# A change to a kernel

A Trainium2 kernel in raw Bass. Each change is traced through the code before it is run; then its result is given, and at the end why.

## The inputs

From the reference program:

~~~python
kernel_name = 'mk_sandwich_d1_jaxref_r8_9dc564'
~~~

The reference program's inputs, by name, type and shape:

~~~text
L0_attn_x: float32 [8, 256, 128]
L0_attn_W_qkv: float32 [128, 384]
L0_attn_b_qkv: float32 [384]
L0_attn_W_out: float32 [128, 128]
L0_attn_b_out: float32 [128]
L0_attn_rel_bias: float32 [257, 16]
L0_ffn_w1_w: float32 [512, 128]
L0_ffn_w1_s: float32 [512]
L0_ffn_w2_w: float32 [512, 128]
L0_ffn_w2_s: float32 [512]
L0_ffn_h1_w: float32 [512, 512]
L0_ffn_h1_s: float32 [512]
L0_ffn_h2_w: float32 [512, 512]
L0_ffn_h2_s: float32 [512]
L0_ffn_w3_w: float32 [128, 512]
L0_ffn_w3_s: float32 [128]
~~~

## The kernel

This version passes the check below. Parts that the changes do not touch are left out, as marked.

~~~python
import concourse.bass as bass
from concourse import mybir
from contextlib import ExitStack
F32 = mybir.dt.float32
F32R = mybir.dt.float32r
I32 = mybir.dt.int32
AX = mybir.AxisListType
ALU = mybir.AluOpType
ACT = mybir.ActivationFunctionType
B, S, D = 8, 256, 128
H, DK = 16, 8
HID = 512
P = 128
EPS = 1e-5
TOK = B * S
NT = TOK // P
TPB = S // P
# ... lines 18 to 21 left out
CH = 512
NCH = TOK // CH
TPC = CH // P
BPC = CH // S
NK = HID // P
PAIRS = H // 2
GROUPS = H // 4
HALF = H // 2
PARTS = 4
KROWS = PARTS * DK
VC = DK + 1
PRING = 4
RANGES = 2
RPAIRS = PAIRS // RANGES
W1, W2, W_H1, W_H2, W3 = 0, HID, 2 * HID, 2 * HID + NK * HID, 2 * HID + 2 * NK * HID
WCOLS = W3 + NK * D
# ... lines 38 to 41 left out
UNITS = ((0, 2), (2, 2), (4, 4), (8, 4), (12, 4))
# ... lines 43 to 48 left out
LOW_AT_SLOT = {2 * s + k: 2 * i + k for i, s in enumerate(BY_PE) for k in range(2)}
def windows(ap, start, step, count, width):
    return bass.AP(tensor=ap.tensor, offset=ap.offset + start, ap=[list(ap.ap[0]), [step, count], [1, width]])
def pair_windows(ap, s):
    return bass.AP(tensor=ap.tensor, offset=ap.offset + 2 * s * WIN,
                   ap=[list(ap.ap[0]), [WIN, 2], [P, 2], [1, S]])
def reverse(ap):
    n = ap.shape[-1]
    return bass.AP(tensor=ap.tensor, offset=ap.offset + n - 1, ap=[list(ap.ap[0]), [-1, n]])
# ... lines 58 to 64 stand in the diff
        def sb(name, shape, dt=F32):
            return ctx.enter_context(nc.sbuf_tensor(name, shape, dt))
        def sem(name):
            return ctx.enter_context(nc.semaphore(name))
        ident = sb("ident", [P, P])
        identr = sb("identr", [P, P], F32R)
        wq_sb = sb("wq_sb", [P, D])
        wk_sb = sb("wk_sb", [P, D])
# ... lines 73 to 78 stand in the diff
        stats = sb("stats", [P, TPC, 6])
        mv = sb("mv", [P, NT, 2])
        rstd = sb("rstd", [P, NT])
        mhalf = sb("mhalf", [P, TPC])
        table_loaded = sb("table_loaded", [P, 1])
        xn = sb("xn", [P, TPC, D])
        xT = sb("xT", [P, CH])
        z_parts = sb("z_parts", [P, 2, TOK], F32R)
        w_hi = sb("w_hi", [P, WCOLS], F32R)
        w_lo = sb("w_lo", [P, WCOLS])
        qk_parts = [view[:, 2 * CH * n:2 * CH * (n + 2)].rearrange("p (a i n) -> p a i n", a=2, i=2)
                    for view in (z_parts[:, :, :].rearrange("p a n -> p (a n)"), w_hi) for n in (0, 2)]
        def unit_of_parts(a, u):
            first, tiles = UNITS[u]
            at = first % TPC * P
# ... lines 94 to 99 stand in the diff
        room = sb("room", [P, max(rows_at + 4 * PAIRS * S, 2 * NK * CH * SLOTS)], F32R)
        table_hi = room[:, hi_at:lo_at].rearrange("p (h c) -> p h c", h=H)
        table_lo = room[:, lo_at:rows_at].rearrange("p (h c) -> p h c", h=2 * len(BY_PE))
        q_rows = room[:, rows_at:rows_at + 2 * PAIRS * S].rearrange("p (a h n) -> p a h n", a=2, h=PAIRS)
        k_rows = room[:, rows_at + 2 * PAIRS * S:rows_at + 4 * PAIRS * S].rearrange(
            "p (a h n) -> p a h n", a=2, h=PAIRS)
        ffn_parts = room[:, 0:2 * NK * CH * SLOTS].rearrange("p (q a k n) -> p q a k n", a=2, q=SLOTS, k=NK)
        vx = sb("vx", [P, NT, H, VC])
        mx = sb("mx", [P, RANGES, TPB, 2, RPAIRS])
        mrow = sb("mrow", [2 * RPAIRS, RANGES, S], F32R)
        zeros = sb("zeros", [2 * PAIRS, S], F32R)
        ones = sb("ones", [2 * PAIRS, S], F32R)
        blank = sb("blank", [P, P], F32R)
        ring = sb("ring", [P, PRING * 4 * S])
        probs = ring[:, :].rearrange("p (a k j n) -> p a k j n", a=PRING, k=2, j=2)
        xT_of = (ring[:, 0:S], ring[:, S:2 * S], ring[:, 4 * S:4 * S + CH], xT[:, :], xT[:, :])
# ... lines 116 to 125 left out
        w3s_sb = sb("w3s_sb", [P, 1])
        act_f = ring[:, 0:2 * NK * CH].rearrange("p (a k n) -> p a k n", a=2, k=NK)
        gate = raw[:, :, :].rearrange("p h c -> p (h c)")[:, 0:2 * CH].rearrange("p (a n) -> p a n", a=2)
        y3T = y_and_z[:, 0:CH]
        w_low_all_0 = xn[:, :, :].rearrange("p t d -> p (t d)")
        x_norm = (xn[:, 0:2, :], xn[:, 2:4, :], y_and_z[:, :].rearrange("p (t d) -> p t d", t=TPC), xn, xn)
        place = [ctx.enter_context(nc.psum_tensor(f"place{i}", [P, 2, 2 * S], F32)) for i in range(3)]
        pv = ctx.enter_context(nc.psum_tensor("pv", [P, 512], F32))
# ... lines 134 to 140 stand in the diff
        Y3_BANK, BACK_BANK = (5, 0), (1, 2)
        def max_tile(i):
            return place[1 + i % 2 if i < PAIRS else i % 3]
# ... lines 144 to 151 stand in the diff
        ident_loaded = sem("ident_loaded")
        qk_w_in = sem("qk_w_in")
        wv_in = sem("wv_in")
        bv_in = sem("bv_in")
        out_w_in = sem("out_w_in")
        raw_in = [sem(f"raw_in{s}") for s in range(PAIRS)]
# ... lines 158 to 160 left out
        blank_set = sem("blank_set")
        bq_scaled = sem("bq_scaled")
# ... lines 163 to 169 stand in the diff
        var_set = sem("var_set")
        rstd_set = sem("rstd_set")
        xn_set = sem("xn_set")
        xnT_ready = sem("xnT_ready")
        xT_set = sem("xT_set")
        q_ready = sem("q_ready")
        k_ready = sem("k_ready")
        v_ready = sem("v_ready")
        qk_hi_set = sem("qk_hi_set")
# ... lines 179 to 185 stand in the diff
        ms_ready = sem("ms_ready")
        ms_read = sem("ms_read")
        mT_ready = sem("mT_ready")
        mrow_set = sem("mrow_set")
# ... lines 190 to 241 left out
            return ffn_parts[:, slot, 0, k, :], ffn_parts[:, slot, 1, k, :]
        LAST = NCH - 1
# ... lines 244 to 254 stand in the diff
        WPIECES = WCOLS // WPIECE
        SPLIT_AT = ((), (0,), (1,), (2, 3), (4, 5, 6, 7), (8, 9, 10), (), ())
        def wait_gate_low(eng, c, k):
            eng.wait_ge((g_lo_pool, g_lo_dve)[k % 2], c * (NK // 2) + k // 2 + 1)
# ... lines 259 to 264 left out
        def wait_max_place(eng, i):
            if 2 <= i < PAIRS:
                eng.wait_ge(ms_read, i - 1)
            elif i == PAIRS:
                eng.wait_ge(ms_read, PAIRS)
            elif i > PAIRS:
# ... lines 271 to 289 stand in the diff
                                  ap=[[1, P], [EXT, 2], [1, WIN]])).then_inc(raw_in[s], 16)
        def send_mrow(eng, b, r):
            eng.wait_ge(mrow_set, b * RANGES + r + 1)
            for half in range(2):
                to = 64 * half + KROWS
                eng.dma_start(q_rows[to:to + 1, b % 2, r * RPAIRS:(r + 1) * RPAIRS, :].bitcast(F32),
                              mrow[half * RPAIRS:(half + 1) * RPAIRS, r, :].bitcast(F32)).then_inc(mrow_in[r], 16)
        @block.sync
        def _(sp):
            xv = x.rearrange("(t p) d -> p t d", p=P)
            def load_x(u):
                first, tiles = UNITS[u]
                sp.dma_start(xs[:, first:first + tiles, :], xv[:, first:first + tiles, :]).then_inc(x_in[u], 16)
            load_x(0)
            sp.dma_start(ident[:, :], ident_in).then_inc(ident_loaded, 16)
            load_x(1)
# ... lines 306 to 318 stand in the diff
                sp.dma_start(bass.AP(tensor=dram.tensor, offset=dram.offset + first * plane,
# ... lines 320 to 342 stand in the diff
                    for rows, dram, second in ((q_rows, q_dram, 0), (k_rows, k_dram, 1)):
                        for n in range(2):
                            to = 64 * half + n * 2 * DK
                            src = bass.AP(tensor=dram.tensor,
                                          offset=n * second * P * TOK + (half * HALF + first) * TOK + b * S,
                                          ap=[[H * TOK, 2 * DK], [TOK, pairs], [1, S]])
                            sp.dma_start(rows[to:to + 2 * DK, b % 2, first:first + pairs, :].bitcast(F32),
                                         src).then_inc(done, 16)
            def load_rows(b, r):
                if b % BPC == 0 and r == 0:
                    sp.wait_ge(parts_out[UNIT_OF[b]], PARTS_OUT)
                for half in range(2):
                    to = 64 * half + KROWS
# ... lines 356 to 373 stand in the diff
            matrices = ((W1, w1), (W2, w2), (W_H1, h1), (W_H2, h2), (W3, w3))
            for b in range(B):
                if b > 0:
                    send_mrow(sp, b, 1)
                if b == 1:
                    for dst, src in ((hs[:, 0, :], s1), (hs[:, 1, :], s2), (hs[:, 2, :], h1s), (hs[:, 3, :], h2s),
                                     (w3s_sb[:, :], w3s)):
                        sp.dma_start(dst, src).then_inc(scales_in, 16)
                if 1 <= b <= len(matrices):
                    at, src = matrices[b - 1]
                    sp.dma_start(w_lo[:, at:at + src.shape[-1]], src).then_inc(ffn_w_in[b - 1], 16)
                if b + 2 < B:
                    sp.wait_ge(st_ready, b * PAIRS + RPAIRS)
                    load_rows(b + 2, 0)
                if b == 0:
                    for dst, src in ((wo_sb[:, :], wo), (bo_bc[:, :], bo.broadcast_to((P, D)))):
                        sp.dma_start(dst, src).then_inc(out_w_in, 16)
# ... lines 391 to 395 left out
                if b + 2 < B:
                    sp.wait_ge(st_ready, b * PAIRS + PAIRS)
                    load_rows(b + 2, 1)
            ov = out.rearrange("(t p) d -> p t d", p=P)
            for c in range(NCH + 1):
                first, tiles = (c * TPC, TPC) if c < LAST else (LAST * TPC + (c - LAST) * TPB, TPB)
                sp.wait_ge(out_set, c + 1)
                sp.dma_start(ov[:, first:first + tiles, :], xs[:, first:first + tiles, :]).then_inc(out_done, 16)
            sp.wait_ge(out_done, (NCH + 1) * 16)
        @block.gpsimd
        def _(pool):
# ... lines 407 to 412 stand in the diff
                pool.wait_ge(var_set, n)
                nc.gpsimd.tensor_tensor(rstd[:, at:at + width], mv[:, at:at + width, 1], mhalf[:, 0:width],
                                        ALU.pow).then_inc(rstd_set, 1)
            def x_inv_std(u):
                inv_std(u + 1, UNITS[u][1], UNITS[u][0])
            def table_high(s):
                pool.wait_ge(raw_in[s], 16)
# ... lines 420 to 435 stand in the diff
                if piece * WPIECE < 4 * CH:
                    pool.wait_ge(parts_out[3], PARTS_OUT)
                elif piece * WPIECE < 8 * CH:
                    pool.wait_ge(parts_out[4], PARTS_OUT)
# ... lines 440 to 445 left out
                nc.gpsimd.tensor_copy(w_hi[:, cols], w_lo[:, cols]).then_inc(w_hi_set, 1)
# ... lines 447 to 452 left out
                if last:
                    pool.wait_ge(v_ready, NU)
                is_0 = xT[:, :] if last else w_hi[:, WCOLS - WPIECE:WCOLS]
                nc.gpsimd.tensor_scalar(is_0, w_lo[:, cols], 0.0, None, ALU.is_equal).then_inc(w_low_is_0_set, 1)
                pool.wait_ge(w_low_is_0_set, piece + 1)
                nc.gpsimd.tensor_tensor(w_low_all_0, w_low_all_0, is_0 if last else is_0.bitcast(F32),
                                        ALU.mult).then_inc(w_low_all_0_set, 1)
# ... lines 460 to 484 left out
        def _(dve):
            nc.vector.memset(blank[:, :].bitcast(F32), 0.0).then_inc(blank_set, 1)
# ... lines 487 to 500 left out
            def x_moments(u):
                first, tiles = UNITS[u]
                dve.wait_ge(x_in[u], 16)
                moments(lambda t: xs[:, first + t, :], tiles, u * 2, first)
            def x_normalize(u):
                first, tiles = UNITS[u]
                dve.wait_ge(rstd_set, u + 1)
                if u >= 3:
                    dve.wait_ge(xnT_ready, 2 if u == 3 else 4)
                for t in range(tiles):
# ... lines 511 to 517 stand in the diff
                    in0=reverse_rows(src) if i == 0 else src, scalar=bq_sb[:, i:i + 1],
                    in1=qk_hi[u][:, i, :].bitcast(F32).rearrange("p (b n) -> p b n", n=S),
                    op0=ALU.add, op1=ALU.subtract).then_inc(qk_lo_set, 1)
            def keep_v(u):
                first, tiles = UNITS[u]
                dve.wait_ge(v_ready, u + 1)
                if u == 0:
                    dve.wait_ge(const_set, 2)
# ... lines 526 to 556 stand in the diff
                    mx[:, s // RPAIRS, :, :, s % RPAIRS].rearrange("p i k -> p k i"),
                    max_tile(b * PAIRS + s)[:, :, :].rearrange("p k (i n) -> p k i n", i=TPB),
                    AX.X, ALU.max, negate=True).then_inc(ms_read, 1)
            def write_bias(i):
                wait_score_place(dve, i)
                nc.vector.tensor_copy(score_tile(i)[:, :, :].rearrange("p k (j n) -> p k j n", j=2),
                                      pair_windows(raw[:, :, :], i % PAIRS)).then_inc(bias_set_dve, 1)
            base = POST_MOMENTS
            def weigh(b, it):
# ... lines 566 to 568 left out
                nc.vector.reciprocal(rsum[:, :], heads[:, :, DK]).then_inc(dve_order, 1)
                dve.wait_ge(dve_order, n)
                nc.vector.tensor_tensor(
                    on[:, it, :].rearrange("p (h d) -> p h d", h=H), heads[:, :, 0:DK],
                    rsum[:, :].rearrange("p (h o) -> p h o", o=1).broadcast_to((P, H, DK)),
                    ALU.mult).then_inc(on_set, 1)
# ... lines 575 to 600 left out
            def z_low(b):
                dve.wait_ge(z_hi_set, b + 1)
                tok = slice(b * S, (b + 1) * S)
                nc.vector.tensor_tensor(z_parts[:, 1, tok], misc[:, 0:S], z_parts[:, 0, tok].bitcast(F32),
# ... lines 605 to 610 stand in the diff
                dve.wait_ge(w_low_top_set, 1)
                nc.vector.tensor_scalar(w_low_top[:, :], w_low_top[:, :], 0.0, None,
# ... lines 613 to 616 left out
            for b in range(B):
                for s in range(PAIRS):
# ... lines 619 to 622 left out
                    if s + 2 in by_dve(b):
                        if b == 0:
                            dve.wait_ge(raw_in[s + 2], 16)
# ... lines 626 to 663 left out
            def gate_product(c, k):
# ... lines 665 to 669 left out
                nc.vector.scalar_tensor_tensor(
                    out=act_f[:, G_HALF[c], k, :], in0=bank[GBANK[k % 2][1]], scalar=hs[:, 1, k:k + 1],
                    in1=gate[:, k % 2, :], op0=ALU.mult, op1=ALU.mult).then_inc(gate_set, 1)
# ... lines 673 to 729 left out
            def end_norm(half):
                n, at = LAST + half, half * TPB
# ... lines 732 to 739 left out
                nc.vector.tensor_tensor(xc, xc, xn[:, at:at + TPB, :], ALU.add).then_inc(out_set, 1)
# ... lines 741 to 754 left out
                end_norm(half)
        @block.scalar
# ... lines 757 to 762 stand in the diff
            nc.scalar.activation(table_loaded[:, :], mhalf[:, 0:1], ACT.Exp)
            def keep_xT(u):
# ... lines 765 to 804 stand in the diff
                    act.wait_ge(pv_ready, b * GROUPS + ((s - PRING) // 2 + 1))
                nc.scalar.activation(probs[:, s % PRING, :, :, :].rearrange("p k j n -> p (k j n)"),
                                     score_tile(b * PAIRS + s)[:, :, :].rearrange("p k n -> p (k n)"),
                                     ACT.Exp).then_inc(exp_done, 1)
            def write_bias(i):
                wait_score_place(act, i)
                nc.scalar.copy(score_tile(i)[:, :, :].rearrange("p k (j n) -> p k j n", j=2),
                               pair_windows(raw[:, :, :], i % PAIRS)).then_inc(bias_set, 1)
            def keep_weighted(b, g):
                act.wait_ge(pv_ready, b * GROUPS + (g + 1))
                nc.scalar.copy(oT[:, b % 2, g, :], reverse(pv[:, 0:S])).then_inc(oT_set, 1)
            def keep_onT(b):
                act.wait_ge(onT_ready, b + 1)
                nc.scalar.copy(onT[:, :], misc[:, 0:S]).then_inc(onT_set, 1)
# ... lines 819 to 825 stand in the diff
                    ahead = b * PAIRS + s + 1
# ... lines 827 to 846 left out
                    if s == 6:
                        if b == 1:
                            keep_xT(4)
                        if b in (2, 3):
# ... lines 851 to 857 stand in the diff
            nc.scalar.activation(table_loaded[:, :], mhalf[:, 0:1], ACT.Silu)
            act.wait_ge(scales_in, 80)
            def gate_silu(c, k):
# ... lines 861 to 864 left out
                nc.scalar.activation(gate[:, k % 2, :], bank[GBANK[k % 2][0]], ACT.Silu,
                                     scale=hs[:, 0, k:k + 1]).then_inc(silu_done, 1)
            def gate_high(c, k):
                act.wait_ge(gate_set, c * NK + (k + 1))
                nc.scalar.copy(parts_of(G_SLOT[c], k)[0], act_f[:, G_HALF[c], k, :]).then_inc(g_hi_act, 1)
            def layer(c, i, outputs=range(NK)):
                ready, done, hi_set, slot, half, at = (
                    (a1_ready, a1_set, a1_hi_set, A1_SLOT, A1_HALF, A1_BANK),
                    (a2_ready, a2_set, a2_hi_set, A2_SLOT, A2_HALF, A2_BANK))[i]
                for k in outputs:
# ... lines 875 to 882 left out
                    nc.scalar.activation(tile, bank[at[c][k]], ACT.Gelu, scale=hs[:, 2 + i, k:k + 1]).then_inc(done, 1)
                    act.wait_ge(done, c * NK + (k + 1))
                    nc.scalar.copy(parts_of(slot[c], k)[0], tile).then_inc(hi_set, 1)
            def keep_y3T(c):
                act.wait_ge(y3_ready, c + 1)
                nc.scalar.mul(y3T[:, :], bank[7], w3s_sb[:, 0:1]).then_inc(y3T_set, 1)
            def keep_y3(c, first=False):
# ... lines 890 to 892 left out
                nc.scalar.copy(xn[:, :, :].rearrange("p t d -> p (t d)"), bank[7]).then_inc(y3_set, 1)
# ... lines 894 to 937 left out
        def _(pe):
            mm = nc.tensor.matmul
            def stream(o, weights, columns, count):
                for _ in range(count):
                    mm(o[:, 0:2 * P], weights[:, :], windows(columns[:, :], 0, 0, 2, P), start=True, stop=True,
                       skip_group_check=True)
# ... lines 944 to 951 stand in the diff
                mm(bank[(QBANK, KBANK)[i][u]][:, 0:UNITS[u][1] * P], w[:, :], xT_of[u], start=True,
# ... lines 953 to 959 stand in the diff
            stream(bank[3], blank, blank, 28)
# ... lines 961 to 999 stand in the diff
                        mm(max_tile(b * PAIRS + s)[:, half, it * S:(it + 1) * S],
# ... lines 1001 to 1010 stand in the diff
                              start=False, stop=True, skip_group_check=True)
                last.then_inc(ms_ready, 1)
            def maxima_T(b, r):
                pe.wait_ge(ms_read, b * PAIRS + RPAIRS * (r + 1))
                for it in range(TPB):
                    last = nc.tensor.transpose(misc[0:2 * RPAIRS, it * P:(it + 1) * P],
                                               mx[:, r, it, :, :].rearrange("p k s -> p (k s)"), ident[:, :])
                last.then_inc(mT_ready, 1)
            def scores(b, s):
                if s % RPAIRS == 0:
                    pe.wait_ge(mrow_in[s // RPAIRS], (b + 1) * MROW_DMAS * 16)
# ... lines 1022 to 1043 left out
            def weighted(b, g):
                pe.wait_ge(exp_done, b * PAIRS + (2 * g + 2))
                if g == 0:
                    pe.wait_ge(v_set, max(UNIT_OF[b] + 1, 3))
# ... lines 1048 to 1068 left out
            def project(b):
                pe.wait_ge(onT_set, b + 1)
                for it in range(TPB):
                    last = mm(misc[:, it * P:(it + 1) * P], onT[:, it * P:(it + 1) * P], wo_sb[:, :],
                              start=True, stop=True)
                last.then_inc(y_ready, 1)
            def norm_T(b):
                pe.wait_ge(z_set, b + 1)
# ... lines 1077 to 1095 stand in the diff
                    scores(b, s)
                    if more:
# ... lines 1098 to 1101 left out
                    if s == 0:
                        if b > 0:
                            weighted(b - 1, GROUPS - 1)
# ... lines 1105 to 1111 stand in the diff
                            weighted(b, s // 2 - 1)
                    if b > 0:
                        if s == 1:
                            pe.wait_ge(mrow_set, b * RANGES + 2)
# ... lines 1116 to 1120 left out
                        if s == 4:
# ... lines 1122 to 1124 left out
                            if not more:
                                pe.wait_ge(y_read, b)
                                pe.wait_ge(w_low_top_set, 2)
                                mm(misc[0:1, 0:P], w_low_top[:, :], ident[:, :], start=True,
                                   stop=True).then_inc(w_low_row, 1)
                    if b == 0:
                        if s == 1:
                            pe.wait_ge(mrow_set, 2)
                            x_T(3)
                        if s == 2:
# ... lines 1135 to 1144 stand in the diff
                        if b == 1:
                            x_T(4)
                        if b == 2:
                            pe.wait_ge(xT_set, 5)
                        if b in (2, 3):
                            q_and_k(4, b - 2)
                        if b == 4:
                            v(4)
                    if s == 5 and more:
                        if b == 0:
                            pe.wait_ge(v_set, 4)
                        else:
                            pe.wait_ge(y_read, b)
                        maxima_T(b + 1, 0)
                    if s == 7 and b > 0 and more:
# ... lines 1160 to 1166 stand in the diff
                            pe.wait_ge(mrow_set, b * RANGES + 3)
                        norm_T(b - 1)
            weighted(B - 1, GROUPS - 1)
            def product(o, weight, x, exact, first=True, last=True):
                hi, lo = x
                w = w_hi[:, weight]
                mm(o, w, hi, start=first, stop=False)
                done = mm(o, w, lo, start=False, stop=last and exact)
# ... lines 1175 to 1180 left out
            def gate(c, k, exact):
# ... lines 1182 to 1187 left out
                product(bank[GBANK[k % 2][1]], columns(W2, 0, k, HID), zc, exact).then_inc(up_ready, 1)
# ... lines 1189 to 1221 left out
            def last_layer3(exact):
                pe.wait_ge(a2_set, 2 * NK + 3)
                def part(half, j):
# ... lines 1225 to 1232 left out
                for half in range(2):
                    part(half, NK - 1).then_inc(last_y3_ready[half], 1)
# ... lines 1235 to 1239 left out
            def last_tokens_back(half):
                pe.wait_ge(a2_set, 2 * NK + 4 + half)
                pe.wait_ge(last_y3T_set[half], 1)
                for t in range(TPB):
                    at = half * S + t * P
# ... lines 1245 to 1306 left out
def kernel(**inputs):
# ... lines 1308 to 1310 left out
    a = {k.removeprefix("L0_"): np.asarray(v) for k, v in inputs.items()}
    w = a["attn_W_qkv"]
    bqkv = a["attn_b_qkv"]
    rel = np.ascontiguousarray(a["attn_rel_bias"].T)[SLOT_HEAD]
    pad = ((0, 0), (P - 1, EXT - REL - (P - 1)))
    col = lambda v: v.reshape(-1, 1)
    by_dim = lambda m: m.reshape(-1, H, DK).transpose(0, 2, 1).reshape(-1, D)
# ... lines 1318 to 1327 stand in the diff
        "h1": weights(a["ffn_h1_w"]), "h1s": tiles(a["ffn_h1_s"]),
        "h2": weights(a["ffn_h2_w"]), "h2s": tiles(a["ffn_h2_s"]),
        "w3": weights(a["ffn_w3_w"]), "w3s": col(a["ffn_w3_s"]),
        "ident_in": np.eye(P, dtype=np.float32),
    }
    arrays = {k: np.ascontiguousarray(v) for k, v in arrays.items()}
    nc = bacc.Bacc("TRN2", target_bir_lowering=False, num_devices=1)
    args = [nc.dram_tensor(k, v.shape, mybir.dt.from_np(v.dtype), kind="ExternalInput").ap() for k, v in arrays.items()]
# ... lines 1336 to 1339 left out
~~~

## The check

Each version is built for the chip and then run in the instruction-level simulator with its race detector on. The run must end, and the outputs must be finite and agree with the reference within bounds. A version can fail by a data race, a semaphore race, a deadlock, NaN or inf, wrong values, a read of memory that it has not written, or a refusal by the build. The simulator fills memory that was never written with NaN and refuses most reads of bytes that still belong to an earlier tile. The race detector takes semaphore waits and drains, with what follows from them, as order. Queue order serves between TensorE's matmuls and transposes, except in the row-tile case below; on another engine it does not order a compute instruction's write after an earlier compute instruction's read, whatever the distance. It also counts as data races, when nothing orders them, two engines on one PSUM bank and 32-partition quadrant, reads included; two matmuls from different row tiles of one tiling mode into one bank and quadrant; and two Pool instructions in which different Q7 cores both read or both write the same 16 partitions, the cores being counted from each operand's start partition. A wait on an engine's compute instruction covers its earlier compute instructions. Most reads of SBUF or PSUM bytes last written under another tensor's name are refused, padding included.

## Change 1, to the kernel above

~~~diff
--- before.py
+++ after.py
@@ -58,7 +58,7 @@
 def reverse_rows(ap):
     (row, m), (_, n) = ap.ap[1], ap.ap[2]
     return bass.AP(tensor=ap.tensor, offset=ap.offset + n - 1, ap=[list(ap.ap[0]), [row, m], [-1, n]])
-def build(nc, x, wq, wk, wv, bqk, bv, wo, bo, ext, w1, s1, w2, s2, h1, h1s, h2, h2s, w3, w3s,
+def build(nc, x, wq, wk, wv, bqk, brows, bv, wo, bo, ext, w1, s1, w2, s2, h1, h1s, h2, h2s, w3, w3s,
           ident_in, out):
     ctx = ExitStack()
     with ctx:
@@ -73,6 +73,9 @@
         wv_sb = sb("wv_sb", [P, D])
         wo_sb = sb("wo_sb", [P, D])
         bq_sb = sb("bq_sb", [P, 2])
+        brows_sb = sb("brows_sb", [P, 2, PAIRS + 1])
+        low_bias = sb("low_bias", [P, 2, PAIRS])
+        minus_ident = sb("minus_ident", [P, P], F32R)
         bv_bc = sb("bv_bc", [P, D])
         bo_bc = sb("bo_bc", [P, D])
         xs = sb("xs", [P, NT, D])
@@ -94,6 +97,8 @@
             return qk_parts[first // TPC][:, a, :, at:at + tiles * P]
         qk_hi = [unit_of_parts(0, u) for u in range(NU)]
         qk_lo = [unit_of_parts(1, u) for u in range(NU)]
+        row_w = w_lo[:, 0:2 * PAIRS * P].rearrange("p (a s n) -> p a s n", a=2, s=PAIRS)
+        taken = [qk_parts[0][:, n, :, 0:S] for n in range(2)]
         raw = sb("raw", [P, H, WIN])
         hi_at, lo_at = 0, H * WIN
         rows_at = lo_at + 2 * len(BY_PE) * WIN
@@ -134,7 +139,8 @@
         misc = ctx.enter_context(nc.psum_tensor("misc", [P, 512], F32))
         bank = [place[0][:, 0, :], place[0][:, 1, :], place[1][:, 0, :], place[1][:, 1, :],
                 place[2][:, 0, :], place[2][:, 1, :], pv[:, :], misc[:, :]]
-        TBANK, QBANK, KBANK, VBANK = (0, 4, 0, 7, 7), (1, 6, 1, 7, 7), (2, 7, 0, 7, 7), (3, 5, 6, 7, 7)
+        TBANK, QBANK, KBANK, VBANK = (7, 7, 6, 7, 7), (None, 5, 6, 7, 7), (None, 4, 7, 7, 7), (6, 6, 6, 7, 7)
+        T_AT, V_AT = (0, S, 0, 0, 0), (0, S, 0, 0, 0)
         GBANK = ((0, 1), (2, 3))
         A1_BANK = ((4, 5, 6, 0), (1, 2, 3, 4), (6, 4, 5, 0), (1, 2, 3, 6))
         A2_BANK = ((5, 6, 0, 1), (2, 3, 4, 5), (4, 5, 0, 1), (2, 3, 6, 4))
@@ -144,8 +150,6 @@
         def score_tile(i):
             return place[i % 3]
         SHARED = PAIRS - 2
-        q_first = nc.dram_tensor("q_first", (PARTS, P, S), F32, kind="Internal").ap()
-        k_first = nc.dram_tensor("k_first", (PARTS, P, S), F32, kind="Internal").ap()
         q_dram = nc.dram_tensor("q_parts", (2, P, TOK), F32, kind="Internal").ap()
         k_dram = nc.dram_tensor("k_parts", (3, P, TOK), F32, kind="Internal").ap()
         x_in = [sem(f"x_in{u}") for u in range(NU)]
@@ -163,7 +167,16 @@
         identr_set = sem("identr_set")
         ones_set = sem("ones_set")
         extra_in = sem("extra_in")
-        table_hi_set = sem("table_hi_set")
+        brows_in = sem("brows_in")
+        brows_scaled = sem("brows_scaled")
+        low_bias_set = sem("low_bias_set")
+        minus_set = sem("minus_set")
+        row_zeros = sem("row_zeros")
+        row_w_set = [sem(f"row_w_set{i}") for i in range(2)]
+        row_ready = sem("row_ready")
+        taken_set = sem("taken_set")
+        row_less = sem("row_less")
+        rows_set = sem("rows_set")
         table_hi_pool = sem("table_hi_pool")
         table_lo_set = sem("table_lo_set")
         dve_order = sem("dve_order")
@@ -179,7 +192,6 @@
         qk_lo_set = sem("qk_lo_set")
         v_set = sem("v_set")
         parts_out = [sem(f"parts_out{u}") for u in range(NU)]
-        first_rows_in = [sem(f"first_rows_in{r}") for r in range(RANGES)]
         second_rows_in = sem("second_rows_in")
         rows_in = [[sem(f"rows_in{r}{p}") for p in range(2)] for r in range(RANGES)]
         mrow_in = [sem(f"mrow_in{r}") for r in range(RANGES)]
@@ -244,11 +256,9 @@
         ZERO_DMAS = 2
         MROW_DMAS = 2
         PARTS_OUT = 4 * 16
-        FIRST_DMAS = 4
         SECOND_DMAS = 8
         ROW_DMAS = 8
         POST_MOMENTS = 2 * NU
-        TABLE_BY_ACT = 6
         scale = float(1.0 / DK ** 0.5)
         def matrix_of(piece):
             return sum(piece * WPIECE >= at for at in (W2, W_H1, W_H2, W3))
@@ -271,19 +281,20 @@
                 eng.wait_ge(exp_done, i - PAIRS)
         def wait_score_place(eng, i):
             if i == 0:
-                eng.wait_ge(qk_lo_set, 6)
+                eng.wait_ge(rows_set, 2 * PAIRS)
             elif i == 1:
                 eng.wait_ge(ms_read, PAIRS - 1)
             elif i + SHARED < B * PAIRS:
                 eng.wait_ge(ms_read, i + SHARED + 1)
             else:
                 eng.wait_ge(exp_done, i - 2)
-        def first_rows(eng, rows, dram, r):
+        def spread_weights(copy, i):
+            weights = (wq_sb, wk_sb)[i][:, :]
             for half in range(2):
-                src = bass.AP(tensor=dram.tensor, offset=(half * HALF + r * RPAIRS) * S,
-                              ap=[[H * S, KROWS], [S, RPAIRS], [1, S]])
-                eng.dma_start(rows[64 * half:64 * half + KROWS, 0, r * RPAIRS:(r + 1) * RPAIRS, :].bitcast(F32),
-                              src).then_inc(first_rows_in[r], 16)
+                src = bass.AP(tensor=weights.tensor, offset=weights.offset + half * PAIRS,
+                              ap=[list(weights.ap[0]), [1, PAIRS], [0, PARTS], [H, DK]])
+                to = row_w[:, i, :, 64 * half:64 * half + KROWS].rearrange("p s (a d) -> p s a d", a=PARTS)
+                copy(to, src).then_inc(row_w_set[i], 1)
         def load_table(eng, s):
             eng.dma_start(raw[:, 2 * s:2 * s + 2, :],
                           bass.AP(tensor=ext.tensor, offset=2 * s * EXT,
@@ -306,13 +317,16 @@
             load_table(sp, 0)
             load_x(2)
             load_table(sp, 1)
+            load_table(sp, 2)
             sp.wait_ge(ones_set, 2)
             for half in range(2):
                 to = 64 * half + KROWS
                 for rows, src in ((q_rows, zeros), (k_rows, ones)):
-                    sp.dma_start(rows[to:to + 1, :, :, :].bitcast(F32), src[:, :].bitcast(F32)).then_inc(extra_in, 16)
+                    sp.dma_start(rows[to:to + 1, 1, :, :].bitcast(F32), src[0:PAIRS, :].bitcast(F32)).then_inc(extra_in, 16)
+            load_table(sp, 3)
+            load_table(sp, 4)
             load_x(3)
-            load_table(sp, 2)
+            load_table(sp, 5)
             def store_twice(dram, first, step, src, done):
                 plane, row = dram.ap[0][0], dram.ap[1][0]
                 at = src.ap[0][0]
@@ -320,23 +334,17 @@
                                      ap=[[row, P], [step * plane, 2], [1, src.shape[-1]]]),
                              bass.AP(tensor=src.tensor, offset=src.offset,
                                      ap=[[at, P], [0, 2], [1, src.shape[-1]]])).then_inc(done, 16)
-            def store_first():
-                for i, (dram, hi_step) in enumerate(((q_first, 2), (k_first, 3))):
-                    sp.wait_ge(qk_hi_set, i + 1)
-                    store_twice(dram, 0, hi_step, qk_hi[0][:, i, :].bitcast(F32), parts_out[0])
-                    sp.wait_ge(qk_lo_set, i + 1)
-                    store_twice(dram, 1, 4 - hi_step if i else 2, qk_lo[0][:, i, :].bitcast(F32), parts_out[0])
             def store_parts(u):
                 first, tiles = UNITS[u]
                 tok = slice(first * P, (first + tiles) * P)
                 for i, dram in enumerate((q_dram, k_dram)):
-                    sp.wait_ge(qk_hi_set, u * 2 + i + 1)
+                    sp.wait_ge(qk_hi_set, (u - 1) * 2 + i + 1)
                     hi = qk_hi[u][:, i, :].bitcast(F32)
                     if i == 0:
                         sp.dma_start(dram[0, :, tok], hi).then_inc(parts_out[u], 16)
                     else:
                         store_twice(dram[:, :, tok], 0, 2, hi, parts_out[u])
-                    sp.wait_ge(qk_lo_set, u * 2 + i + 1)
+                    sp.wait_ge(qk_lo_set, (u - 1) * 2 + i + 1)
                     sp.dma_start(dram[1, :, tok], qk_lo[u][:, i, :].bitcast(F32)).then_inc(parts_out[u], 16)
             def row_dmas(b, first, pairs, done):
                 for half in range(2):
@@ -356,18 +364,10 @@
                     sp.dma_start(q_rows[to:to + 1, b % 2, r * RPAIRS:(r + 1) * RPAIRS, :].bitcast(F32),
                                  zeros[0:RPAIRS, :].bitcast(F32)).then_inc(rows_in[r][b % 2], 16)
                 row_dmas(b, r * RPAIRS, RPAIRS, rows_in[r][b % 2])
-            store_first()
-            sp.wait_ge(parts_out[0], PARTS_OUT)
-            first_rows(sp, q_rows, q_first, 0)
-            load_table(sp, 3)
             store_parts(1)
-            first_rows(sp, q_rows, q_first, 1)
-            first_rows(sp, k_rows, k_first, 1)
-            load_table(sp, 4)
-            load_table(sp, 5)
+            load_table(sp, 6)
             sp.wait_ge(parts_out[1], PARTS_OUT)
             row_dmas(1, 0, PAIRS, second_rows_in)
-            load_table(sp, 6)
             load_table(sp, 7)
             load_x(4)
             store_parts(2)
@@ -407,6 +407,7 @@
             nc.gpsimd.memset(mhalf[:, :], -0.5).then_inc(const_set, 1)
             nc.gpsimd.memset(zeros[:, :].bitcast(F32), 0.0).then_inc(ones_set, 1)
             nc.gpsimd.memset(ones[:, :].bitcast(F32), 1.0).then_inc(ones_set, 1)
+            nc.gpsimd.memset(row_w, 0.0).then_inc(row_zeros, 1)
             nc.gpsimd.memset(vx[:, :, :, DK:VC], 1.0).then_inc(const_set, 1)
             pool.wait_ge(const_set, 2)
             def inv_std(n, width, at=0):
@@ -420,16 +421,19 @@
                 nc.gpsimd.tensor_copy(table_hi[:, 2 * s:2 * s + 2, :],
                                       raw[:, 2 * s:2 * s + 2, :]).then_inc(table_hi_pool, 1)
             x_inv_std(0)
+            pool.wait_ge(qk_w_in, 48)
+            pool.wait_ge(row_zeros, 1)
+            spread_weights(nc.gpsimd.tensor_copy, 1)
             x_inv_std(1)
             x_inv_std(2)
-            x_inv_std(3)
-            for s in range(TABLE_BY_ACT, PAIRS):
+            for s in range(PAIRS):
                 table_high(s)
             for i, s in enumerate(BY_PE):
-                pool.wait_ge(table_hi_pool, s - TABLE_BY_ACT + 1)
+                pool.wait_ge(table_hi_pool, s + 1)
                 nc.gpsimd.tensor_tensor(table_lo[:, 2 * i:2 * i + 2, :], raw[:, 2 * s:2 * s + 2, :],
                                         table_hi[:, 2 * s:2 * s + 2, :].bitcast(F32),
                                         ALU.subtract).then_inc(table_lo_set, 1)
+            x_inv_std(3)
             x_inv_std(4)
             def split_weights(piece):
                 pool.wait_ge(ffn_w_in[matrix_of(piece)], 16)
@@ -511,7 +515,7 @@
                     last = normalize(x_norm[u][:, t, :], xs[:, first + t, :], t, first)
                 last.then_inc(xn_set, 1)
             def q_and_k_low(u, i):
-                dve.wait_ge(qk_hi_set, u * 2 + (i + 1))
+                dve.wait_ge(qk_hi_set, (u - 1) * 2 + (i + 1))
                 src = bank[(QBANK, KBANK)[i][u]][:, 0:UNITS[u][1] * P].rearrange("p (b n) -> p b n", n=S)
                 nc.vector.scalar_tensor_tensor(
                     out=qk_lo[u][:, i, :].rearrange("p (b n) -> p b n", n=S),
@@ -526,31 +530,33 @@
                     dve.wait_ge(bv_in, 16)
                 nc.vector.tensor_tensor(
                     vx[:, first:first + tiles, :, 0:DK],
-                    bank[VBANK[u]][:, 0:tiles * P].rearrange("p (t h d) -> p t h d", t=tiles, h=H),
+                    bank[VBANK[u]][:, V_AT[u]:V_AT[u] + tiles * P].rearrange("p (t h d) -> p t h d", t=tiles, h=H),
                     bv_bc[:, :].rearrange("p (o h d) -> p o h d", o=1, h=H).broadcast_to((P, tiles, H, DK)),
                     ALU.add).then_inc(v_set, 1)
             x_moments(0)
-            x_normalize(0)
             dve.wait_ge(qk_w_in, 48)
             nc.vector.tensor_scalar(wq_sb[:, :], wq_sb[:, :], scale, None, ALU.mult).then_inc(bq_scaled, 1)
             nc.vector.tensor_scalar(bq_sb[:, 0:1], bq_sb[:, 0:1], scale, None, ALU.mult).then_inc(bq_scaled, 1)
+            dve.wait_ge(row_zeros, 1)
+            dve.wait_ge(bq_scaled, 1)
+            spread_weights(nc.vector.tensor_copy, 0)
+            x_normalize(0)
+            dve.wait_ge(brows_in, 16)
+            nc.vector.tensor_scalar(brows_sb[:, 0, 0:PAIRS], brows_sb[:, 0, 0:PAIRS], scale, None,
+                                    ALU.mult).then_inc(brows_scaled, 1)
+            dve.wait_ge(brows_scaled, 1)
+            nc.vector.tensor_tensor(low_bias[:, :, :], brows_sb[:, :, 0:PAIRS],
+                                    brows_sb[:, :, PAIRS:PAIRS + 1].broadcast_to((P, 2, PAIRS)),
+                                    ALU.mult).then_inc(low_bias_set, 1)
             x_moments(1)
             dve.wait_ge(ident_loaded, 16)
+            nc.vector.tensor_scalar(minus_ident[:, :], ident[:, :], -1.0, None, ALU.mult).then_inc(minus_set, 1)
             nc.vector.tensor_copy(identr[:, :], ident[:, :]).then_inc(identr_set, 1)
             x_normalize(1)
-            q_and_k_low(0, 0)
-            q_and_k_low(0, 1)
             x_moments(2)
             q_and_k_low(1, 0)
             q_and_k_low(1, 1)
             x_normalize(2)
-            keep_v(0)
-            keep_v(1)
-            x_moments(3)
-            x_normalize(3)
-            q_and_k_low(2, 0)
-            q_and_k_low(2, 1)
-            keep_v(2)
             def maxima(b, s):
                 dve.wait_ge(ms_ready, b * PAIRS + s + 1)
                 nc.vector.tensor_reduce(
@@ -605,6 +611,15 @@
                                         ALU.subtract).then_inc(z_lo_set, 1)
             for s in range(PAIRS):
                 maxima(0, s)
+                if s == 0:
+                    keep_v(0)
+                if s == 1:
+                    keep_v(1)
+                if s in (4, 5):
+                    q_and_k_low(2, s - 4)
+            keep_v(2)
+            x_moments(3)
+            x_normalize(3)
             def largest_low():
                 dve.wait_ge(w_low_all_0_set, WPIECES + 1)
                 nc.vector.tensor_reduce(w_low_top[:, :], w_low_all_0, AX.X, ALU.min).then_inc(w_low_top_set, 1)
@@ -757,6 +772,7 @@
         def _(act):
             for dst, src in ((wq_sb, wq), (wk_sb, wk), (bq_sb, bqk)):
                 act.dma_start(dst[:, :], src).then_inc(qk_w_in, 16)
+            act.dma_start(brows_sb[:, :, :].rearrange("p a s -> p (a s)"), brows).then_inc(brows_in, 16)
             act.dma_start(wv_sb[:, :], wv).then_inc(wv_in, 16)
             act.dma_start(bv_bc[:, :], bv.broadcast_to((P, D))).then_inc(bv_in, 16)
             act.wait_ge(const_set, 1)
@@ -765,40 +781,54 @@
                 act.wait_ge(xnT_ready, u + 1)
                 if u == 4:
                     act.wait_ge(v_ready, 4)
-                nc.scalar.copy(xT_of[u], bank[TBANK[u]][:, 0:UNITS[u][1] * P]).then_inc(xT_set, 1)
+                nc.scalar.copy(xT_of[u], bank[TBANK[u]][:, T_AT[u]:T_AT[u] + UNITS[u][1] * P]).then_inc(xT_set, 1)
             def q_and_k_high(u, i):
-                act.wait_ge((q_ready, k_ready)[i], u + 1)
+                act.wait_ge((q_ready, k_ready)[i], u)
                 src = bank[(QBANK, KBANK)[i][u]][:, 0:UNITS[u][1] * P].rearrange("p (b n) -> p b n", n=S)
                 nc.scalar.activation(qk_hi[u][:, i, :].rearrange("p (b n) -> p b n", n=S),
                                      reverse_rows(src) if i == 0 else src, ACT.Identity,
                                      bias=bq_sb[:, i:i + 1]).then_inc(qk_hi_set, 1)
-            def table_high(s):
-                act.wait_ge(raw_in[s], 16)
-                nc.scalar.copy(table_hi[:, 2 * s:2 * s + 2, :], raw[:, 2 * s:2 * s + 2, :]).then_inc(table_hi_set, 1)
+            def row_bank(s, i):
+                return bank[s % 2][:, i * S:(i + 1) * S]
+            def take(s):
+                act.wait_ge(row_ready, s + 1)
+                if s > 1:
+                    act.wait_ge(row_less, s - 1)
+                for i in range(2):
+                    nc.scalar.activation(taken[s % 2][:, i, :], row_bank(s, i), ACT.Identity,
+                                         scale=brows_sb[:, i, PAIRS:PAIRS + 1],
+                                         bias=low_bias[:, i, s:s + 1]).then_inc(taken_set, 1)
+            def keep_rows(s):
+                act.wait_ge(row_less, s + 1)
+                for i, rows in enumerate((q_rows, k_rows)):
+                    src = row_bank(s, i)
+                    nc.scalar.activation(rows[:, 0, s, :], reverse(src) if i == 0 else src, ACT.Identity,
+                                         bias=brows_sb[:, i, s:s + 1]).then_inc(rows_set, 1)
             keep_xT(0)
+            act.wait_ge(brows_scaled, 1)
+            act.wait_ge(low_bias_set, 1)
+            take(0)
+            keep_xT(1)
+            take(1)
+            keep_rows(0)
             act.wait_ge(bq_scaled, 2)
-            q_and_k_high(0, 0)
-            q_and_k_high(0, 1)
-            keep_xT(1)
             q_and_k_high(1, 0)
             q_and_k_high(1, 1)
-            table_high(0)
-            table_high(1)
-            keep_xT(2)
-            act.wait_ge(parts_out[0], PARTS_OUT)
-            first_rows(act, k_rows, k_first, 0)
-            q_and_k_high(2, 0)
-            q_and_k_high(2, 1)
-            for s in range(2, TABLE_BY_ACT - 1):
-                table_high(s)
+            keep_rows(1)
+            for s in range(2, PAIRS):
+                take(s)
+                keep_rows(s)
+                if s == 5:
+                    keep_xT(2)
             def minus_max(b, r):
                 act.wait_ge(mT_ready, b * RANGES + r + 1)
                 if b > 0:
                     act.wait_ge(mrow_in[r], b * MROW_DMAS * 16)
                 nc.scalar.copy(mrow[:, r, :], misc[0:2 * RPAIRS, 0:S]).then_inc(mrow_set, 1)
+            q_and_k_high(2, 0)
             minus_max(0, 0)
             send_mrow(act, 0, 0)
-            table_high(TABLE_BY_ACT - 1)
+            q_and_k_high(2, 1)
             def probabilities(b, s):
                 act.wait_ge(st_ready, b * PAIRS + (s + 1))
                 if not (b == 0 and s < PRING):
@@ -819,7 +849,6 @@
             def keep_zT(b):
                 act.wait_ge(zT_ready, b + 1)
                 nc.scalar.copy(z_parts[:, 0, b * S:(b + 1) * S], misc[:, 0:S]).then_inc(z_hi_set, 1)
-            act.wait_ge(v_ready, 3)
             write_bias(0)
             for b in range(B):
                 for s in range(PAIRS):
@@ -851,7 +880,7 @@
                             q_and_k_high(4, b - 2)
                     if s == 7 and b > 0 and b + 1 < B:
                         if b == 1:
-                            for u in range(3):
+                            for u in range(1, 3):
                                 act.wait_ge(parts_out[u], PARTS_OUT)
                         keep_zT(b - 1)
             keep_weighted(B - 1, GROUPS - 1)
@@ -944,8 +973,8 @@
             def x_T(u):
                 pe.wait_ge(xn_set, u + 1)
                 for t in range(UNITS[u][1]):
-                    last = nc.tensor.transpose(bank[TBANK[u]][:, t * P:(t + 1) * P], x_norm[u][:, t, :],
-                                               ident[:, :])
+                    at = T_AT[u] + t * P
+                    last = nc.tensor.transpose(bank[TBANK[u]][:, at:at + P], x_norm[u][:, t, :], ident[:, :])
                 last.then_inc(xnT_ready, 1)
             def q_and_k(u, i):
                 w, ready = ((wq_sb, q_ready), (wk_sb, k_ready))[i]
@@ -953,7 +982,8 @@
                    stop=True).then_inc(ready, 1)
             def v(u):
                 for t in range(UNITS[u][1]):
-                    last = mm(bank[VBANK[u]][:, t * P:(t + 1) * P], xT_of[u][:, t * P:(t + 1) * P], wv_sb[:, :],
+                    at = V_AT[u] + t * P
+                    last = mm(bank[VBANK[u]][:, at:at + P], xT_of[u][:, t * P:(t + 1) * P], wv_sb[:, :],
                               start=True, stop=True)
                 last.then_inc(v_ready, 1)
             pe.wait_ge(blank_set, 1)
@@ -961,39 +991,42 @@
             pe.wait_ge(ident_loaded, 16)
             x_T(0)
             stream(bank[5], blank, blank, 3)
+            def row_products(s):
+                if s > 1:
+                    pe.wait_ge(rows_set, 2 * (s - 1))
+                for i in range(2):
+                    if s == 0:
+                        pe.wait_ge(row_w_set[i], 2)
+                    last = mm(bank[s % 2][:, i * S:(i + 1) * S], row_w[:, i, s, :], xT_of[0], start=(i == 0), stop=False,
+                              skip_group_check=True)
+                last.then_inc(row_ready, 1)
+            def row_lows(s):
+                pe.wait_ge(taken_set, 2 * s + 2)
+                mm(bank[s % 2].rearrange("p (a n) -> p a n", a=2), minus_ident[:, :], taken[s % 2], start=False,
+                   stop=True, skip_group_check=True).then_inc(row_less, 1)
             pe.wait_ge(xT_set, 1)
-            pe.wait_ge(qk_w_in, 48)
-            pe.wait_ge(bq_scaled, 1)
-            q_and_k(0, 0)
-            q_and_k(0, 1)
-            pe.wait_ge(wv_in, 16)
-            v(0)
+            row_products(0)
             x_T(1)
-            stream(bank[5], blank, blank, 3)
+            pe.wait_ge(minus_set, 1)
+            row_products(1)
+            row_lows(0)
             pe.wait_ge(xT_set, 2)
             q_and_k(1, 0)
             q_and_k(1, 1)
+            pe.wait_ge(wv_in, 16)
+            v(0)
             v(1)
-            stream(bank[0], blank, blank, 8)
-            x_T(2)
-            stream(bank[4], blank, blank, 6)
-            pe.wait_ge(xT_set, 3)
-            pe.wait_ge(qk_lo_set, 1)
-            q_and_k(2, 0)
-            q_and_k(2, 1)
-            pe.wait_ge(qk_lo_set, 3)
-            v(2)
-            stream(bank[4], blank, blank, 26)
             def rows(r, b, half, s):
                 return r[64 * half:64 * half + KROWS + 1, b % 2, s, :]
             def max_scores(b, s):
                 if s % RPAIRS == 0:
-                    if b == 0:
-                        pe.wait_ge(first_rows_in[s // RPAIRS], FIRST_DMAS * 16)
-                    elif b == 1:
+                    if b == 1:
+                        pe.wait_ge(extra_in, 4 * 16)
                         pe.wait_ge(second_rows_in, SECOND_DMAS * 16)
                     else:
                         pe.wait_ge(rows_in[s // RPAIRS][b % 2], b // 2 * (ROW_DMAS + ZERO_DMAS) * 16)
+                if b == 0:
+                    pe.wait_ge(rows_set, 2 * s + 2)
                 wait_max_place(pe, b * PAIRS + s)
                 for it in range(TPB):
                     for half in range(2):
@@ -1001,10 +1034,8 @@
                            rows(q_rows, b, half, s)[:, it * P:(it + 1) * P], rows(k_rows, b, half, s),
                            start=(it == 0), stop=False, skip_group_check=True)
             def max_bias(b, s):
-                if b == 0 and s < TABLE_BY_ACT:
-                    pe.wait_ge(table_hi_set, s + 1)
-                elif b == 0:
-                    pe.wait_ge(table_hi_pool, s - TABLE_BY_ACT + 1)
+                if b == 0:
+                    pe.wait_ge(table_hi_pool, s + 1)
                 for half in range(2):
                     last = mm(max_tile(b * PAIRS + s)[:, half, :], identr[:, :],
                               windows(table_hi[:, 2 * s + half, :], 0, P, 2, S),
@@ -1077,19 +1108,28 @@
                 for it in range(TPB):
                     last = nc.tensor.transpose(misc[:, it * P:(it + 1) * P], z[:, it, :], ident[:, :])
                 last.then_inc(zT_ready, 1)
-            pe.wait_ge(qk_lo_set, 2)
-            pe.wait_ge(v_set, 1)
             pe.wait_ge(identr_set, 1)
-            pe.wait_ge(extra_in, 4 * 16)
             for s in range(PAIRS):
+                if s + 1 < PAIRS:
+                    row_lows(s + 1)
+                if s + 2 < PAIRS:
+                    row_products(s + 2)
                 if s == 1:
-                    pe.wait_ge(xT_set, 2)
-                    pe.wait_ge(v_set, 2)
+                    pe.wait_ge(qk_lo_set, 2)
                 max_scores(0, s)
                 max_bias(0, s)
-                if s == RPAIRS:
-                    pe.wait_ge(qk_lo_set, 4)
+                if s == 3:
+                    pe.wait_ge(v_set, 2)
+                    x_T(2)
+                if s == 4:
+                    pe.wait_ge(xT_set, 3)
                     maxima_T(0, 0)
+                    q_and_k(2, 0)
+                if s == 6:
+                    pe.wait_ge(mrow_set, 1)
+                    q_and_k(2, 1)
+            pe.wait_ge(qk_lo_set, 3)
+            v(2)
             for b in range(B):
                 more = b + 1 < B
                 for s in range(PAIRS):
@@ -1105,7 +1145,7 @@
                         if b > 1:
                             pe.wait_ge(z_lo_set, b - 1)
                         if b == 0:
-                            pe.wait_ge(mrow_set, 1)
+                            pe.wait_ge(qk_lo_set, 4)
                         maxima_T(b, 1)
                     else:
                         if s % 2 == 0:
@@ -1135,10 +1175,10 @@
                             pe.wait_ge(xT_set, 4)
                             q_and_k(3, 0)
                         if s == 3:
-                            pe.wait_ge(qk_lo_set, 7)
+                            pe.wait_ge(qk_lo_set, 5)
                             q_and_k(3, 1)
                         if s == 4:
-                            pe.wait_ge(qk_lo_set, 8)
+                            pe.wait_ge(qk_lo_set, 6)
                             v(3)
                     if s == 6 and 1 <= b <= 4:
                         pe.wait_ge(mrow_set, b * RANGES + 3)
@@ -1160,7 +1200,7 @@
                         if b == 1:
                             pe.wait_ge(xT_set, 5)
                         elif b in (2, 3):
-                            pe.wait_ge(qk_lo_set, 7 + b)
+                            pe.wait_ge(qk_lo_set, 5 + b)
                         elif b == 4:
                             pe.wait_ge(v_set, 5)
                         else:
@@ -1318,10 +1358,23 @@
     by_slot = lambda m: m.reshape(-1, H, DK)[:, SLOT_HEAD].reshape(-1, D)
     tiles = lambda v: v.reshape(NK, P).T
     weights = lambda m: m.T.reshape(NK, P, -1).transpose(1, 0, 2).reshape(P, -1)
+    brows = np.zeros((P, 2, PAIRS), np.float32)
+    low_rows = np.zeros((P, 2, 1), np.float32)
+    lows = ((1, 3), (1, 2))
+    for i in range(2):
+        bias = bqkv[i * D:(i + 1) * D].reshape(2, PAIRS, DK)
+        for half in range(2):
+            for part in range(PARTS):
+                at = 64 * half + part * DK
+                brows[at:at + DK, i] = bias[half].T
+                low_rows[at:at + DK, i] = part in lows[i]
+        brows[[KROWS, 64 + KROWS], 1] = 1
+    brows = np.concatenate([brows, low_rows], axis=2).reshape(P, -1)
     arrays = {
         "x": a["attn_x"].reshape(TOK, D),
         "wq": by_dim(w[:, 0:D]), "wk": by_dim(w[:, D:2 * D]), "wv": by_slot(w[:, 2 * D:3 * D]),
-        "bqk": np.concatenate([by_dim(bqkv[None, 0:D]).T, by_dim(bqkv[None, D:2 * D]).T], axis=1), "bv": by_slot(bqkv[None, 2 * D:3 * D]),
+        "bqk": np.concatenate([by_dim(bqkv[None, 0:D]).T, by_dim(bqkv[None, D:2 * D]).T], axis=1),
+        "brows": brows, "bv": by_slot(bqkv[None, 2 * D:3 * D]),
         "wo": a["attn_W_out"].reshape(H, DK, D)[SLOT_HEAD].reshape(D, D), "bo": a["attn_b_out"][None, :],
         "ext": np.pad(rel, pad, mode="edge")[:, ::-1],
         "w1": a["ffn_w1_w"].T, "s1": tiles(a["ffn_w1_s"]), "w2": a["ffn_w2_w"].T, "s2": tiles(a["ffn_w2_s"]),
~~~

### Trace

1. Hunks in order.
 - The signature gains `brows`; SBUF gains `brows_sb`, `low_bias`, `minus_ident` (F32R), the view `row_w` on `w_lo`, and `taken` on `qk_parts[0]`.
 - The banks of transposes, q, k and v move: TBANK (7,7,6,7,7), QBANK (None,5,6,7,7), KBANK (None,4,7,7,7), VBANK (6,6,6,7,7), with half offsets T_AT and V_AT.
 - `q_first`, `k_first`, `first_rows_in`, `table_hi_set` go; ten row semaphores come.
 - `wait_score_place(0)` now waits `rows_set` 16; `spread_weights` is new.
 - SP: only slot 1 gets extra rows by DMA, `store_first` goes, tables 2 to 6 load earlier, the `qk_hi_set`/`qk_lo_set` counts drop by 2.
 - Pool: memset of `row_w`, the k spread, all eight `table_high`, `x_inv_std(3)` later.
 - DVE: q spread, bias rows, `minus_ident`; `keep_v` and `q_and_k_low(2,·)` move among the maxima.
 - ACT: `take` and `keep_rows`; PE: `row_products` and `row_lows`.
 - Host: `brows` is built and placed between `bqk` and `bv`.

2. Are the row weights right? `spread_weights` reads offset `half * PAIRS`, steps [1,8],[0,4],[16,8]: column half*8+s+16*d. `by_dim` lays columns as d*16+head, so this is head half*8+s, repeated four times. It lands in columns 64*half..+32 of each 128-wide block. Other columns keep zero from the memset. DVE waits `row_zeros` 1 and `bq_scaled` 1; Pool waits `qk_w_in` 48 and `row_zeros` 1. Each half increments `row_w_set[i]`, and PE waits for 2 of each.

3. Do the parts agree with the DMA layout of later batches? There q rows are hi, lo, hi, lo, and k rows hi, lo, lo, hi (planes 0,1 then 1,2, plane 2 a copy of hi). `lows = ((1, 3), (1, 2))` matches. Row 32 and row 96 get zero plus `brows` = 1 for k and 0 for q. That stands in for the old extra DMA on slot 0, and since later row loads touch 32 partitions per half, the k ones last.

4. Arithmetic per row: `take` gives round(m*x + m*b) with m 0 or 1. `row_lows` adds -1 times that to the same PSUM. `keep_rows` adds b: hi rows give round(x+b), low rows the remainder. q is reversed only in `keep_rows`, after the subtraction, so columns agree. The q bias is scaled by DVE before `low_bias`, which waits `brows_scaled` 1; `wq_sb` is scaled before the spread.

5. PSUM bits: `start=(i == 0)` clears bank s%2 over all four quadrants and writes 0:256. The i=1 product finds clear bits in 256:512 and overwrites; the Trainium skill's page on PSUM states both. `row_lows` has `start=False` over 512 columns, all bits set, so it adds. Operands are F32R written by DVE and ACT, with out [P,2,256] and moving [P,2,256].

6. Reuse in the row pipeline. s=0 bank 0, s=1 bank 1, s=2 bank 0: `row_products(2)` waits `rows_set` 2, after `keep_rows(0)`. s=7: waits `rows_set` 12, after `keep_rows(5)`. `taken[0]` is rewritten by `take(2)` after `row_less` 1, i.e. `row_lows(0)`. ACT and PE sit on one bank only in turns: `row_ready`, `taken_set`, `row_less`, `rows_set`.

7. Do the three engines block each other? PE before the loop: products 0, transpose 1, products 1, lows 0, then q/k/v. ACT: xT 0, take 0, xT 1, take 1, keep 0, then highs of unit 1. Every wait has an earlier producer. Loop s=4: `row_lows(5)` and `row_products(6)` precede `xT_set` 3; ACT reaches `keep_xT(2)` after `keep_rows(5)`, which needs `row_less` 6, just issued. Loop s=6: `row_lows(7)` precedes `mrow_set` 1, whose ACT instruction follows `keep_rows(7)` and `q_and_k_high(2,0)`; `mT_ready` 1 came at s=4. DVE stalls in `q_and_k_low(2,0)` after `maxima(0,4)`; PE at s=6 needs only `ms_read` 5. At s=7 it needs 6, which comes after that low, whose producer is already free. `q_and_k_low(2,1)` needs `k_ready` 2 from s=6. No cycle.

8. Bank 7: `x_T(1)` writes the other half while `keep_xT(0)` could read. Closed by `pe.wait_ge(xT_set, 1)`. `maxima_T(0,0)` comes after `xT_set` 2; `q_and_k(2,1)` after `mrow_set` 1; `maxima_T(0,1)` after `qk_lo_set` 4.

9. Bank 6: `keep_v(0)` waits only `v_ready` 1 while `v(1)` writes columns 256:512. Can they collide? On DVE `keep_v(0)` stands after `maxima(0, 0)`, whose `ms_ready` 1 is raised by a matmul later than `v(1)` in PE order. Matmuls complete in order, so `v(1)` is done. `x_T(2)` waits `v_set` 2, `q_and_k(2,0)` waits `xT_set` 3, `v(2)` waits `qk_lo_set` 3, and `weighted` waits `v_set` of at least 3.

10. Banks 4 and 5 with `max_tile(1)` = place[2]: PE waits `qk_lo_set` 2 at s=1. `max_tile(0)` uses banks 2 and 3, idle. `score_tile(0)` = banks 0 and 1, freed by `rows_set` 16.

11. Removed `act.wait_ge(v_ready, 3)`: the exps overwrite `ring`, where `xT_of[0..2]` lie. `probabilities(0,0)` waits `st_ready` 1, raised by scores issued after `v(2)`, so all readers are done. PE's lost `qk_w_in` and `bq_scaled` waits are implied by `row_w_set`.

12. Shared memory: `w_lo` is reloaded by SP from b=1, after `mrow_set` of batch 1, which lies behind all row products. `taken` shares `z_parts`, rewritten by `keep_zT(0)` at b=1, s=7; ACT had waited `row_less` 8. `parts_out[0]` has no increment left, and the printed waits use units 1 to 4: `for u in range(1, 3)`, `parts_out[1]`, `parts_out[3]`, `parts_out[4]`, and `UNIT_OF[b]` for b≥2.

13. Counts: unit 1 gives `qk_lo_set` 2, unit 2 gives 4, unit 3 gives 6, unit 4 gives 8. Waits 5, 6, and 5+b = 7, 8 fit. `q_ready` waits `u`, and units start at 1.

14. Tables: Pool takes s=0..7 and PE waits `s + 1`. Tables 6 and 7 need `store_parts(1)`, fed before the maxima. `x_inv_std(3)` waits for moments after all maxima, with the table lows before it. `x_normalize(3)` overwrites `xn` after `xnT_ready` 2.

15. `extra_in` now covers slot 1 only and is waited at b=1. `send_mrow(act,0,0)` overwrites row 32 after `mrow_set` 1, which follows `ms_read` 4 and ACT's own rows. SBUF grows by about 650 bytes per partition; the total cannot be formed because sizes such as WIN are left out. Some loop lines of ACT and DVE are also hidden.

16. Nothing printed fails. The riskiest new access is `keep_v(0)` reading bank 6 beside `v(1)`, closed by the `ms_ready` wait in `maxima(0, 0)`. The forecast is a pass, with the hidden lines and the space total as remaining risk.

Verdict before the run: it passes the check (chance of passing: 85 in 100).

### Result

The version passed the check. It also gave the right result on a Trainium2 chip.

## Why change 1 passed

A near version deadlocked:

~~~text
DeadlockException: Deadlock detected!
simulate(): machine quiescent with 32 timeline(s) still parked — deadlock:
  core 0 I-1409: parked on SemWait { wait: SyncWait { sync_type: semaphore, id: 139, ant_name: Some("row_less"), wait_mode: sem_ge_imm, wait_value: Some(7), wait_reg: None }, receive_overhead_ns: 8 }
  core 0 I-2226: parked on SemWait { wait: SyncWait { sync_type: semaphore, id: 141, ant_name: Some("table_hi_pool"), wait_mode: sem_ge_imm, wait_value: Some(5), wait_reg: None }, receive_overhead_ns: 29 }
[cut]
~~~

From that version to this one (the hunks that bear on the fault; 4 others are left out):

~~~diff
--- before.py
+++ after.py
@@ -415,10 +422,11 @@
                                       raw[:, 2 * s:2 * s + 2, :]).then_inc(table_hi_pool, 1)
             x_inv_std(0)
+            pool.wait_ge(qk_w_in, 48)
+            pool.wait_ge(row_zeros, 1)
+            spread_weights(nc.gpsimd.tensor_copy, 1)
             x_inv_std(1)
             x_inv_std(2)
             for s in range(PAIRS):
                 table_high(s)
-                if s == 3:
-                    x_inv_std(3)
             for i, s in enumerate(BY_PE):
                 pool.wait_ge(table_hi_pool, s + 1)
@@ -426,4 +434,5 @@
                                         table_hi[:, 2 * s:2 * s + 2, :].bitcast(F32),
                                         ALU.subtract).then_inc(table_lo_set, 1)
+            x_inv_std(3)
             x_inv_std(4)
             def split_weights(piece):
~~~

The place most easily broken is Pool's position for `x_inv_std(3)`. It calls `inv_std(4, ...)`, which stops Pool at `pool.wait_ge(var_set, n)` with n = 4. On DVE, `x_moments(3)` stands after the whole `maxima(0, s)` loop and `keep_v(2)`. Each of those maxima needs `max_bias(0, s)`, and PE there waits `pe.wait_ge(table_hi_pool, s + 1)`, up to 8.

In the passing version Pool runs `for s in range(PAIRS): table_high(s)` and the table lows first, and only then `x_inv_std(3)`. All eight increments therefore come before the wait that depends on them.

The near version had `if s == 3: x_inv_std(3)` inside that loop. Pool stops after four tables, waiting for moments that DVE issues only after `maxima(0, 7)`. The message's wait for `table_hi_pool` 5 fits PE at `max_bias(0, 4)`. The wait for `row_less` 7 fits ACT in `keep_rows(6)`: `row_lows(6)` is issued at s = 5, which PE never reaches. Pool's and DVE's own parked lines are cut, so their part is read from the code.

The rule comes from the code: each engine passes its waits in program order, so a wait must not precede the increments its own producer needs.

The trace in hindsight. The forecast was right. Step 14 holds the deciding order: "`x_inv_std(3)` waits for moments after all maxima, with the table lows before it". It states this without showing the cycle an earlier position would make. Step 7 tests the blocking of PE, ACT and DVE only and leaves Pool out, and step 16 names `keep_v(0)` as the riskiest place instead.

One count is false. Step 1: "ten row semaphores come". There are ten new names but eleven semaphores, because `row_w_set` is a list of two.

The pass settles the two doubts left in steps 15 and 16: the SBUF total and the hidden ACT and DVE loop lines did not break this version.

To carry over. When work on one engine is moved behind a loop, as `x_moments(3)` is behind the maxima, find every wait on its result and check that the waiting engine has first issued all the increments that loop needs, here the eight `table_high` copies on Pool.
